# A change to a kernel

A Trainium2 kernel in raw Bass. Each change is traced through the code before it is run; then its result is given, and at the end why.

## The reference

~~~python
import numpy as np
import jax
import jax.numpy as jnp
def _softmax(x, axis=-1):
    return jax.nn.softmax(x, axis=axis)
def _gelu(x):
    return jax.nn.gelu(x, approximate=True)
def _silu(x):
    return jax.nn.silu(x)
def _sigmoid(x):
    return jax.nn.sigmoid(x)
def _layernorm(x, axis=-1, eps=1e-05):
    m = jnp.mean(x, axis=axis, keepdims=True)
    v = jnp.var(x, axis=axis, keepdims=True)
    return (x - m) / jnp.sqrt(v + eps)
def _scatter_add(tgt, idx, src, axis=0):
    return tgt.at[idx].add(src)
def _segment_sum(src, seg, n):
    return jax.ops.segment_sum(src, seg, n)
kernel_name = 'mk_recurrent_d1_jaxref_r8_1856e0'
def setup_inputs(seed: int=0):
    np.random.seed(seed)
    _w = jnp.asarray
    def _L0_attn_setup():
        import math
        import jax, jax.numpy as jnp
        import numpy as np
        N_HEADS = 32
        ALIBI_BIAS_MAX = 8
        def _alibi_slopes(n_heads, alibi_bias_max=8):
            _n = 2 ** math.ceil(math.log2(n_heads))
            m = jnp.arange(1, _n + 1, dtype=jnp.float32) * (alibi_bias_max / _n)
            slopes = 1.0 / jnp.power(2.0, m)
            if _n != n_heads:
                slopes = jnp.concatenate([slopes[1::2], slopes[::2]])[:n_heads]
            return slopes
        key = jax.random.key(seed)
        k1, k2, k3 = jax.random.split(key, 3)
        B, S, D = (1, 256, 512)
        x = jax.random.normal(k1, (B, S, D), dtype=jnp.float32)
        w_qkv = jax.random.normal(k2, (3 * D, D), dtype=jnp.float32) * 0.02
        b_qkv = jnp.zeros((3 * D,), dtype=jnp.float32)
        w_out = jax.random.normal(k3, (D, D), dtype=jnp.float32) * 0.02
        b_out = jnp.zeros((D,), dtype=jnp.float32)
        return {'x': x, 'w_qkv': w_qkv, 'b_qkv': b_qkv, 'w_out': w_out, 'b_out': b_out}
    _L0_attn_in = _L0_attn_setup()
    def _L0_ffn_setup():
        import jax, jax.numpy as jnp
        import numpy as np
        _TRIPLES = [(1, 2, 3), (1, 4, 5), (1, 7, 6), (2, 4, 6), (2, 5, 7), (3, 4, 7), (3, 6, 5)]
        def _oct_struct():
            S = np.zeros((8, 8, 8), np.float32)
            S[0, 0, 0] = 1.0
            for i in range(1, 8):
                S[0, i, i] = 1.0
                S[i, 0, i] = 1.0
                S[i, i, 0] = -1.0
            for a, b, c in _TRIPLES:
                for x, y, z in ((a, b, c), (b, c, a), (c, a, b)):
                    S[x, y, z] = 1.0
                    S[y, x, z] = -1.0
            return jnp.asarray(S)
        S_OCT = _oct_struct()
        N_EMBD = 512
        HIDDEN = 1366
        def ternary_dequant(W):
            scale = jnp.mean(jnp.abs(W))
            Wq = scale * jnp.clip(jnp.round(W / scale), -1.0, 1.0)
            return W + jax.lax.stop_gradient(Wq - W)
        def oct_ternary_linear(xp, W):
            Wq = ternary_dequant(W)
            M = jnp.einsum('jik,jod->koid', S_OCT, Wq)
            return jnp.einsum('...id,koid->...ko', xp, M)
        key = jax.random.key(seed)
        k1, k2, k3, k4 = jax.random.split(key, 4)
        B, T = (2, 256)
        d8, h8 = (N_EMBD // 8, HIDDEN // 8)
        std_in = 1.0 / np.sqrt(N_EMBD)
        std_h = 1.0 / np.sqrt(HIDDEN)
        return {'x': jax.random.normal(k1, (B, T, N_EMBD), jnp.float32), 'w_gate': jax.random.normal(k2, (8, h8, d8), jnp.float32) * std_in, 'w_up': jax.random.normal(k3, (8, h8, d8), jnp.float32) * std_in, 'w_down': jax.random.normal(k4, (8, d8, h8), jnp.float32) * std_h}
    _L0_ffn_in = _L0_ffn_setup()
    _d = {'L0_attn_x': _L0_attn_in['x'], 'L0_attn_w_qkv': _L0_attn_in['w_qkv'], 'L0_attn_b_qkv': _L0_attn_in['b_qkv'], 'L0_attn_w_out': _L0_attn_in['w_out'], 'L0_attn_b_out': _L0_attn_in['b_out'], 'L0_ffn_w_gate': _L0_ffn_in['w_gate'], 'L0_ffn_w_up': _L0_ffn_in['w_up'], 'L0_ffn_w_down': _L0_ffn_in['w_down']}
    _x0 = _d['L0_attn_x']
    _d['L0_attn_x'] = jax.random.normal(jax.random.fold_in(jax.random.key(seed), 1), (2, 1024, 512), dtype=_x0.dtype)
    del _x0
    return _d
def reference(L0_attn_x, L0_attn_w_qkv, L0_attn_b_qkv, L0_attn_w_out, L0_attn_b_out, L0_ffn_w_gate, L0_ffn_w_up, L0_ffn_w_down):
    def _L0_attn_ref(x, w_qkv, b_qkv, w_out, b_out):
        import math
        import jax, jax.numpy as jnp
        import numpy as np
        N_HEADS = 32
        ALIBI_BIAS_MAX = 8
        def _alibi_slopes(n_heads, alibi_bias_max=8):
            _n = 2 ** math.ceil(math.log2(n_heads))
            m = jnp.arange(1, _n + 1, dtype=jnp.float32) * (alibi_bias_max / _n)
            slopes = 1.0 / jnp.power(2.0, m)
            if _n != n_heads:
                slopes = jnp.concatenate([slopes[1::2], slopes[::2]])[:n_heads]
            return slopes
        B, S, D = x.shape
        H = N_HEADS
        hd = D // H
        qkv = jnp.einsum('bsd,od->bso', x, w_qkv) + b_qkv
        q, k, v = jnp.split(qkv, 3, axis=-1)
        q = q.reshape(B, S, H, hd)
        k = k.reshape(B, S, H, hd)
        v = v.reshape(B, S, H, hd)
        scale = 1.0 / math.sqrt(hd)
        scores = jnp.einsum('bqhd,bkhd->bhqk', q, k) * scale
        slopes = _alibi_slopes(H, ALIBI_BIAS_MAX)
        positions = jnp.arange(1 - S, 1, dtype=jnp.float32)
        alibi = slopes[:, None] * positions[None, :]
        scores = scores + alibi[None, :, None, :]
        causal = jnp.arange(S)[:, None] >= jnp.arange(S)[None, :]
        scores = jnp.where(causal[None, None, :, :], scores, jnp.float32(-1000000000.0))
        attn = jax.nn.softmax(scores, axis=-1)
        out = jnp.einsum('bhqk,bkhd->bqhd', attn, v).reshape(B, S, D)
        return jnp.einsum('bsd,od->bso', out, w_out) + b_out
    def _L0_ffn_ref(x, w_gate, w_up, w_down):
        import jax, jax.numpy as jnp
        import numpy as np
        _TRIPLES = [(1, 2, 3), (1, 4, 5), (1, 7, 6), (2, 4, 6), (2, 5, 7), (3, 4, 7), (3, 6, 5)]
        def _oct_struct():
            S = np.zeros((8, 8, 8), np.float32)
            S[0, 0, 0] = 1.0
            for i in range(1, 8):
                S[0, i, i] = 1.0
                S[i, 0, i] = 1.0
                S[i, i, 0] = -1.0
            for a, b, c in _TRIPLES:
                for x, y, z in ((a, b, c), (b, c, a), (c, a, b)):
                    S[x, y, z] = 1.0
                    S[y, x, z] = -1.0
            return jnp.asarray(S)
        S_OCT = _oct_struct()
        N_EMBD = 512
        HIDDEN = 1366
        def ternary_dequant(W):
            scale = jnp.mean(jnp.abs(W))
            Wq = scale * jnp.clip(jnp.round(W / scale), -1.0, 1.0)
            return W + jax.lax.stop_gradient(Wq - W)
        def oct_ternary_linear(xp, W):
            Wq = ternary_dequant(W)
            M = jnp.einsum('jik,jod->koid', S_OCT, Wq)
            return jnp.einsum('...id,koid->...ko', xp, M)
        B, T, D = x.shape
        xp = x.reshape(B, T, 8, D // 8)
        gate = oct_ternary_linear(xp, w_gate).reshape(B, T, -1)
        up = oct_ternary_linear(xp, w_up).reshape(B, T, -1)
        h = jax.nn.silu(gate) * up
        hp = h.reshape(B, T, 8, h.shape[-1] // 8)
        out = oct_ternary_linear(hp, w_down).reshape(B, T, D)
        return out
    x = L0_attn_x
    xn = _layernorm(x, axis=-1)
    s = _L0_attn_ref(xn, L0_attn_w_qkv, L0_attn_b_qkv, L0_attn_w_out, L0_attn_b_out)
    g = _silu(_L0_ffn_ref(xn, L0_ffn_w_gate, L0_ffn_w_up, L0_ffn_w_down))
    x = x + s * g
    return x
_drawn_inputs = setup_inputs
def setup_inputs(seed=0):
    import zlib
    import numpy as np
    out = dict(_drawn_inputs(seed))
    spreads = {'L0_attn_b_qkv': (0.0, 0.8), 'L0_attn_b_out': (0.0, 0.8)}
    factors = {'L0_attn_w_qkv': 8.0,
     'L0_attn_w_out': 8.0,
     'L0_ffn_w_gate': 5.778,
     'L0_ffn_w_up': 5.581,
     'L0_ffn_w_down': 5.571}
    for name, (base, spread) in spreads.items():
        noise = np.random.default_rng([zlib.crc32(name.encode()), seed]).standard_normal(out[name].shape)
        drawn = base * np.exp(spread * noise) if base else spread * noise
        out[name] = jnp.asarray(drawn.astype(out[name].dtype))
    for name, factor in factors.items():
        out[name] = (out[name] * factor).astype(out[name].dtype)
    return out
~~~

## The kernel

This version passes the check below. Parts that the changes do not touch are left out, as marked.

~~~python
import concourse.bass as bass
from concourse import mybir
from contextlib import ExitStack
B, S, D, H = 2, 1024, 512, 32
HD = D // H
T = B * S
P = 128
KT = D // P
CH = 512
NCH = T // CH
TT = CH // P
OC = 8
HO, DO = 1366 // OC, D // OC
HID = OC * HO
HT = -(-HID // P)
GRP = HO // 2
EPS = 1e-5
TRIPLES = [(1, 2, 3), (1, 4, 5), (1, 7, 6), (2, 4, 6), (2, 5, 7), (3, 4, 7), (3, 6, 5)]
QH = 4
NQ = H // QH
QUADS = B * NQ
KB = S // P
ROWS_QK = 3 * HD
ROWS_MAX = ROWS_QK + 3
ROWS_ALL = ROWS_MAX + 2
HALF = P // 2
PAIRS = QH // 2
# ... lines 28 to 35 left out
LOWEST = -3.0e38
X_SCALE = 256.0
H_SCALE = 2.0 ** -19
def octonion():
    by = [[None] * OC for _ in range(OC)]
# ... lines 41 to 55 left out
LN_STEPS = 4 + 4 + 1 + 4 + 4
# ... lines 57 to 59 left out
def max_tiles():
    out = []
    for half in range(2):
        for qb in range(4 * half, KB):
            keys = min(CH, P * (qb + 1) - CH * half)
            n = min(CH // keys, PAIRS)
            for pair in range(0, PAIRS, n):
                out += [(qb, u, pair, n, CH * half, keys) for u in range(2)]
            if half and keys == P:
                out[-1:] = [(qb, 1, pair, 1, CH * half, keys) for pair in range(PAIRS)]
    return out
def masked_tile(qb, k0, keys):
    return k0 + keys == (qb + 1) * P
# ... lines 73 to 76 left out
ROWS_AT = 5
# ... lines 78 to 83 left out
STEPS = steps()
NST = len(STEPS)
COLS = [sum(w for _, _, w in blocks) for _, blocks in STEPS]
DIAG = [n for n, (c, blocks) in enumerate(STEPS) if blocks[0][0] >= 4 * c]
ENDS = [max(n for n, st in enumerate(STEPS) if st[0] == c) for c in range(S // CH)]
# ... lines 89 to 92 left out
LAG = 3
PSLOTS = 5
LATE = [t % SLOTS for t in (QUADS - 3, QUADS - 2)]
def position(u, i):
    if isinstance(u, int) and u == 0:
        at = i - (i > ROWS_AT)
        return at, at % MRING
    if isinstance(u, int) and u == QUADS:
        return QUADS * NITEM - 1, (QUADS * NITEM - 1) % MRING
    return u * NITEM - 1 + i, (i - 1) % MRING
def interleave(first, ahead, lead):
    main = []
    for n in range(NST):
        if n >= LAG:
            main.append(("products", 0, n - LAG, 4 * COLS[n - LAG]))
        elif not first:
            main.append(("products", -1, NST + n - LAG, 4 * COLS[NST + n - LAG]))
        main += [("scores", 0, (n, pair), COLS[n] + P * len(STEPS[n][1]) * (n in DIAG)) for pair in range(2)]
    items = [(1, i) for i in range(LEAD, NITEM)] if ahead else []
    items += [(2, i) for i in (range(LEAD) if lead else [ROWS_AT])] if ahead else []
    cost = [PARTS_COST if i == ROWS_AT else MAXT[i - (i > ROWS_AT)][3] * MAXT[i - (i > ROWS_AT)][5] + 64 for _, i in items]
    whole, done, out, spent = sum(m[3] for m in main) * (1 if lead else LAST_PACE), 0, [], 0
    for m in main:
        out.append(m[:3])
        done += m[3]
        while items and (spent + cost[0] / 2) * whole <= done * (sum(cost) + spent):
            spent += cost.pop(0)
            out.append(("maximum", *items.pop(0)))
    return out + [("maximum", *x) for x in items]
def program(nc, x, w_qkv, b_qkv, w_out, b_out, w_gate, w_up, w_down, alibi, out):
    f32, f32r, bf16, f16, i32 = mybir.dt.float32, mybir.dt.float32r, mybir.dt.bfloat16, mybir.dt.float16, mybir.dt.int32
    ALU, ACT, AX = mybir.AluOpType, mybir.ActivationFunctionType, mybir.AxisListType
    q_scr = nc.dram_tensor("q_scr", [B, 2, D, S], f16, kind="Internal").ap()
    k_scr = nc.dram_tensor("k_scr", [B, 2, D, S], f16, kind="Internal").ap()
    c_scr = nc.dram_tensor("c_scr", [ROWS_MAX - ROWS_QK, PAIRS, S], f16, kind="Internal").ap()
# ... lines 128 to 130 left out
    r_scr = nc.dram_tensor("r_scr", [B, 2, NQ, QH, CH], f32, kind="Internal").ap()
# ... lines 132 to 134 left out
    with top:
        def alloc(stack, name, shape, dt):
            return stack.enter_context(nc.sbuf_tensor(name, shape, dt))
        def sem(name):
            return top.enter_context(nc.semaphore(name))
        psum = top.enter_context(nc.psum_tensor("psum", [P, 8, CH], f32))
# ... lines 141 to 144 left out
        causal = alloc(top, "causal", [P, 2, P], bf16)
        unit = alloc(top, "unit", [P, 2, P], bf16)
        exp_scale = alloc(top, "exp_scale", [P, 1], f32)
        ahead = alloc(top, "ahead", [P, CH], bf16)
        ones = alloc(top, "ones", [P, P], f32)
        primer = alloc(top, "primer", [P, 16], f32)
        OH = alloc(top, "OH", [P, KT, D], f32r)
# ... lines 152 to 158 left out
        MG = alloc(ffn, "MG", [P, KT, 2, HID], f16)
        MD = alloc(ffn, "MD", [P, HT, D], f16)
# ... lines 161 to 210 left out
        def pe_gated(pe, c, bank, free, beside):
            for t in range(HT):
                for w in range(2):
                    p, n = GU0 + 2 * t + w, hidden_rows(t)
                    free(c, p)
                    for kt in range(KT):
                        wt = MG[:, kt, w, t * P:t * P + n]
                        nc.tensor.matmul(bank(p)[0:n], wt, X16H[:, kt, :], start=(kt == 0), stop=False)
                        last = nc.tensor.matmul(bank(p)[0:n], wt, X16L[:, kt, :], start=False, stop=(kt == KT - 1))
                    last.then_inc(tile_done, 1)
                    beside(p)
            for t in range(TT):
                p, tok = DN0 + t, slice(t * P, (t + 1) * P)
                free(c, p)
                for k in range(HT):
# ... lines 226 to 228 left out
                    nc.tensor.matmul(bank(p), HHs[0:n, k, tok], MD[0:n, k, :], start=(k == 0), stop=False)
                    last = nc.tensor.matmul(bank(p), HLs[0:n, k, tok], MD[0:n, k, :], start=False, stop=(k == HT - 1))
                last.then_inc(tile_done, 1)
                beside(p)
        def act_gated(act, c, bank, beside):
# ... lines 234 to 237 left out
            for t in range(HT):
# ... lines 239 to 242 left out
                nc.scalar.activation(hid[t % NSIG][0:n], bank(p)[0:n], ACT.Sigmoid, scale=sig_scale[0:n, 0:1]).then_inc(sig_done, 1)
# ... lines 244 to 247 left out
            for t in range(TT):
# ... lines 249 to 252 left out
                nc.scalar.activation(hid[(HT + t) % NSIG][:], bank(p), ACT.Sigmoid, scale=ffn_scale[:, 0:1]).then_inc(sig_done, 1)
                beside(p)
        def dve_gated(dve, c, bank, beside):
            for t in range(HT):
                p, n, h = GU0 + 2 * t, hidden_rows(t), hid[t % NSIG]
                dve.wait_ge(sig_done, c * (HT + TT) + t + 1)
                nc.vector.tensor_tensor(h[0:n], bank(p)[0:n], h[0:n], ALU.mult).then_inc(evac_done, 1)
# ... lines 260 to 262 left out
                nc.vector.scalar_tensor_tensor(out=h[0:n], in0=bank(p + 1)[0:n], scalar=H_SCALE, in1=h[0:n],
                                               op0=ALU.mult, op1=ALU.mult).then_inc(evac_done, 1)
                beside(p + 1)
            for t in range(TT):
                dve.wait_ge(sig_done, c * (HT + TT) + HT + t + 1)
                dve.wait_ge(g_stored[t % 2], c * (TT // 2 * 16) + t // 2 * 16 + 16)
                nc.vector.scalar_tensor_tensor(out=g_stage[t % 2][:], in0=bank(DN0 + t), scalar=ffn_scale[:, 0:1],
# ... lines 270 to 281 left out
        with one:
            WH = alloc(one, "WH", [P, KT, 3 * D], f32r)
            WL = alloc(one, "WL", [P, KT, 3 * D], f32r)
            XH = alloc(one, "XH", [P, KT, CH], f32r)
            XL = alloc(one, "XL", [P, KT, CH], f32r)
# ... lines 287 to 315 left out
            c_rows = alloc(one, "c_rows", [P, (ROWS_MAX - ROWS_QK) * PAIRS * S // P], f16)
            squares = [MD[:, KT * i:KT * (i + 1), :].rearrange("p k d -> p (k d)").bitcast(bf16) for i in range(2)]
            bsquares = MD[:, 2 * KT, 0:2 * KT].bitcast(bf16)
            half = alloc(one, "half", [P, 3], f32)
# ... lines 320 to 325 left out
            RING = 6
# ... lines 327 to 333 left out
            def dve_normalise(dve, c, stage):
                base = c * LN_STEPS
# ... lines 336 to 346 left out
                if stage == 2:
                    dve.wait_ge(ln_step, base + 8)
                    nc.vector.tensor_scalar(var_eps[:], moments[:, :, 1], EPS, None, ALU.add).then_inc(ln_step, 1)
                if stage == 3:
                    dve.wait_ge(std_done, c + 1)
                    nc.vector.reciprocal(rstd0[:], std[:]).then_inc(ln_step, 1)
                    dve.wait_ge(ln_step, base + 10)
                    nc.vector.tensor_tensor(newton[:, 0], var_eps[:], rstd0[:], ALU.mult).then_inc(ln_step, 1)
                    dve.wait_ge(ln_step, base + 11)
                    nc.vector.scalar_tensor_tensor(out=newton[:, 1], in0=newton[:, 0], scalar=-0.5, in1=rstd0[:],
                                                   op0=ALU.mult, op1=ALU.mult).then_inc(ln_step, 1)
                    dve.wait_ge(ln_step, base + 12)
                    nc.vector.scalar_tensor_tensor(out=rstd[:], in0=newton[:, 1], scalar=1.5, in1=rstd0[:],
                                                   op0=ALU.add, op1=ALU.mult).then_inc(ln_step, 1)
                if stage == 4:
                    dve.wait_ge(ln_step, base + 13)
# ... lines 363 to 368 left out
            def pe_transpose(pe, c, kt):
                if kt >= 2:
                    pe.wait_ge(xl_done, c * 2 * KT + 2 * (kt - 1))
                for t in range(TT):
                    last = nc.tensor.transpose(banks[kt % 2][:, t * P:(t + 1) * P], xin[:, t, kt * P:(kt + 1) * P], identf[:])
                last.then_inc(xt_done, 1)
            def act_split(act, c, kt):
                act.wait_ge(xt_done, c * KT + kt + 1)
                nc.scalar.activation(XH[:, kt, :], banks[kt % 2], ACT.Identity).then_inc(xh_done, 1)
                nc.scalar.activation(X16H[:, kt, :], banks[kt % 2], ACT.Identity, scale=X_SCALE).then_inc(xh_done, 1)
# ... lines 379 to 392 left out
            def _(sp):
# ... lines 394 to 434 left out
            def _(pool):
# ... lines 436 to 438 left out
                nc.gpsimd.memset(causal[:], 0.0).then_inc(s_const, 1)
                nc.gpsimd.memset(unit[:], 0.0).then_inc(s_const, 1)
                nc.gpsimd.memset(ones[:], 1.0).then_inc(s_const, 1)
                nc.gpsimd.memset(ahead[:], 0.0).then_inc(s_const, 1)
                pool.wait_ge(s_const, 7)
                nc.gpsimd.affine_select(out=identf[:], in_=identf[:], compare_op=ALU.not_equal, fill=1.0, base=0,
                                        pattern=[[-1, P]], channel_multiplier=1).then_inc(s_const, 1)
                nc.gpsimd.affine_select(out=identb[:], in_=identb[:], compare_op=ALU.not_equal, fill=1.0, base=0,
                                        pattern=[[-1, P]], channel_multiplier=1).then_inc(s_const, 1)
                nc.gpsimd.affine_select(out=ident16[:], in_=ident16[:], compare_op=ALU.not_equal, fill=1.0, base=0,
                                        pattern=[[-1, P]], channel_multiplier=1).then_inc(s_const, 1)
                for u in range(2):
                    rows = slice(u * HALF, (u + 1) * HALF)
                    pool.wait_ge(s_const, 10 + 2 * u)
                    nc.gpsimd.affine_select(out=causal[rows], in_=causal[rows], compare_op=ALU.is_ge, fill=MASKED, base=0,
                                            pattern=[[HALF, 2], [-1, P]], channel_multiplier=1).then_inc(s_const, 1)
                    pool.wait_ge(s_const, 11 + 2 * u)
                    nc.gpsimd.affine_select(out=unit[rows], in_=unit[rows], compare_op=ALU.not_equal, fill=1.0, base=0,
                                            pattern=[[HALF, 2], [-1, P]], channel_multiplier=1).then_inc(s_const, 1)
                pool.wait_ge(s_const, 14)
                nc.gpsimd.affine_select(out=ahead[:], in_=ahead[:], compare_op=ALU.is_ge, fill=MASKED, base=CH - P,
                                        pattern=[[-1, CH]], channel_multiplier=1).then_inc(s_const, 1)
# ... lines 461 to 481 left out
            def _(act):
                def first(c, behind=lambda m: None):
                    for m in range(2 * KT):
                        act.wait_ge(tile_done, c * TILES + QK0 + m + 1)
                        act.wait_ge(q3_done, c * 2 * KT + m + 1)
                        nc.scalar.activation(rest[m % 2][:], bank_of(QK0 + m), ACT.Identity, bias=bs_col[:, m:m + 1],
                                             scale=qk_scale[:, m // KT:m // KT + 1]).then_inc(q1_done, 1)
# ... lines 489 to 495 left out
                def place_down(i):
                    for k in range(OC):
                        j, sign = OCT[k][i]
                        rows = slice(DO * (k % 2), DO * (k % 2 + 1))
                        nc.scalar.mul(MDn[rows, k // 2, i, :], dtern[rows, j, :], sign).then_inc(mdn_done, 1)
                def behind_first(m):
                    if m in TT_AT:
                        for n in range(2):
                            copy_ternary(2 * TT_AT.index(m) + n)
# ... lines 505 to 526 left out
                for w in range(2):
                    nc.scalar.activation(gtern[:, w].rearrange("p g j d -> p (g j d)"), GN[:, w].rearrange("p g j d -> p (g j d)"), ACT.Abs,
                                         accum_out=asum[0:GRP, w:w + 1]).then_inc(asum_done, 1)
                nc.scalar.activation(dtern[0:DO].rearrange("p j d -> p (j d)"), DN[0:DO].rearrange("p j d -> p (j d)"), ACT.Abs,
                                     accum_out=asum[0:DO, 2:3]).then_inc(asum_done, 1)
# ... lines 532 to 535 left out
                for i in range(2):
                    nc.scalar.activation(squares[i], wslot[i].rearrange("p t d -> p (t d)"), ACT.Square, accum_out=asum[:, 3 + i:4 + i]).then_inc(asum_done, 1)
                    nc.scalar.activation(bsquares[:, KT * i:KT * (i + 1)], bq_col[:, KT * i:KT * (i + 1)], ACT.Square,
                                         accum_out=asum[:, 5 + i:6 + i]).then_inc(asum_done, 1)
# ... lines 540 to 554 left out
                def copy_down(m):
                    rows = hidden_rows(m)
                    act.wait_ge(mdt_done, m + 1)
                    nc.scalar.activation(MD[0:rows, m, :], banks[m % 2][0:rows].bitcast(bf16)[:, 0:D], ACT.Identity).then_inc(md_done, 1)
# ... lines 559 to 564 left out
            def _(dve):
# ... lines 566 to 570 left out
                def qkv(c, behind=lambda m: None):
# ... lines 572 to 576 left out
                    for t in range(TT):
                        dve.wait_ge(tile_done, c * TILES + V0 + t + 1)
                        dve.wait_ge(v_stored[t % 2], c * (TT // 2 * 16) + t // 2 * 16 + 16)
                        nc.vector.tensor_tensor(v_stage[t % 2][:].rearrange("p (q d h) -> p q h d", q=NQ, h=QH),
                                                bank_of(V0 + t).rearrange("p (q h d) -> p q h d", q=NQ, h=QH),
                                                bv_row[:].rearrange("p (q h d) -> p q h d", q=NQ, h=QH), ALU.add).then_inc(evac_done, 1)
                def beside_of(c):
                    def beside(p):
                        if GU0 <= p < DN0:
                            t, up = divmod(p - GU0, 2)
                            if up and t in LN_AT:
                                dve_normalise(dve, c + 1, LN_AT.index(t))
# ... lines 589 to 613 left out
                link(nc.vector.tensor_scalar(root[:].bitcast(i32), bound[:].bitcast(i32), HALF_BIAS, None, ALU.add))
# ... lines 615 to 623 left out
                nc.vector.tensor_scalar(half[:], mean[:], 0.5, None, ALU.mult)
# ... lines 625 to 628 left out
                for w in range(2):
# ... lines 630 to 632 left out
                    nc.vector.scalar_tensor_tensor(out=gtern[:, w].rearrange("p g j d -> p (g j d)"),
                                                   in0=GN[:, w].rearrange("p g j d -> p (g j d)"), scalar=half[0:GRP, w:w + 1], in1=gneg,
                                                   op0=ALU.is_gt, op1=ALU.subtract).then_inc(tern_gu, 1)
                dve.wait_ge(bias_loaded, 32)
                def place_gate_up(k):
                    for i in range(OC):
                        j, sign = OCT[k][i]
                        rows = slice(DO * (i % 2), DO * (i % 2 + 1))
                        last = nc.vector.tensor_scalar(MG[rows, i // 2, :, k * HO:(k + 1) * HO], TTs[rows, :, j, :], sign, None, ALU.mult)
                    last.then_inc(mg_done, 1)
                def place_down(i):
                    for k in range(OC):
                        j, sign = OCT[k][i]
                        rows = slice(DO * (k % 2), DO * (k % 2 + 1))
                        nc.vector.tensor_scalar(MDn[rows, k // 2, i, :], dtern[rows, j, :], sign, None, ALU.mult).then_inc(mdn_done, 1)
                def behind(m):
                    if m == 1:
                        link(nc.vector.tensor_scalar(dneg, DN, nhalf[:, 2:3], None, ALU.is_lt))
                        nc.vector.scalar_tensor_tensor(out=dtern, in0=DN, scalar=half[:, 2:3], in1=dneg,
# ... lines 652 to 667 left out
            def _(pe):
                def free(c, p):
                    pe.wait_ge(evac_done, emptied(c, p))
                def qk(c, behind=lambda m: None):
                    pe.wait_ge(xl_done, c * 2 * KT + 2 * KT)
                    for m in range(2 * KT):
                        cols = slice(m * P, (m + 1) * P)
                        free(c, QK0 + m)
                        for kt in range(KT):
                            nc.tensor.matmul(bank_of(QK0 + m), WH[:, kt, cols], XH[:, kt, :], start=(kt == 0), stop=False)
                            nc.tensor.matmul(bank_of(QK0 + m), WH[:, kt, cols], XL[:, kt, :], start=False, stop=False)
                            last = nc.tensor.matmul(bank_of(QK0 + m), WL[:, kt, cols], XH[:, kt, :], start=False, stop=(kt == KT - 1))
                        last.then_inc(tile_done, 1)
                        behind(m)
                def v(c):
                    for t in range(TT):
                        tok, cols = slice(t * P, (t + 1) * P), slice(2 * D, 3 * D)
                        free(c, V0 + t)
                        for kt in range(KT):
                            nc.tensor.matmul(bank_of(V0 + t), XH[:, kt, tok], WH[:, kt, cols], start=(kt == 0), stop=False)
                            nc.tensor.matmul(bank_of(V0 + t), XH[:, kt, tok], WL[:, kt, cols], start=False, stop=False)
                            last = nc.tensor.matmul(bank_of(V0 + t), XL[:, kt, tok], WH[:, kt, cols], start=False, stop=(kt == KT - 1))
                        last.then_inc(tile_done, 1)
# ... lines 691 to 699 left out
                def transpose_weight(n):
                    og, kt, _, _ = weight(n)
# ... lines 702 to 707 left out
                    for t in range(TT):
                        last = nc.tensor.transpose(banks[2 + n % RING][:, t * P:(t + 1) * P], wslot[og][:, t, kt * P:(kt + 1) * P], identf[:])
                    last.then_inc(wt_done, 1)
# ... lines 711 to 723 left out
                def transpose_ternary(m):
# ... lines 725 to 727 left out
                    for n in range(2 * TT_AT.index(m), 2 * TT_AT.index(m) + 2):
# ... lines 729 to 731 left out
                        dst = banks[n % 2].bitcast(bf16)
                        for jj in range(OC // 2):
                            for g in range(2):
                                at = (jj * 2 + g) * (GRP + 1)
                                for r in range(2):
                                    last = nc.tensor.transpose(dst[DO * r:DO * (r + 1), at:at + GRP],
                                                               gtern[:, w, g, jq * (OC // 2) + jj, :], identb[0:GRP, 0:GRP])
                        last.then_inc(tt_done, 1)
# ... lines 740 to 743 left out
                def transpose_down(m):
                    if m >= 2:
                        pe.wait_ge(md_done, m - 1)
                    dst = banks[m % 2].bitcast(bf16)
                    for k in range(OC // 2):
                        last = nc.tensor.transpose(dst[0:hidden_rows(m), k * P:(k + 1) * P],
                                                   mdn[:, k, m * P:m * P + hidden_rows(m)], identb[:])
                    last.then_inc(mdt_done, 1)
# ... lines 752 to 772 left out
        with two:
# ... lines 774 to 780 left out
            Qs, Ks = ([x[:, i] for x in QKs] for i in range(2))
            spare = [alloc(two, f"spare{i}", [P, KT, CH], f32) for i in range(3)]
            Vs = [alloc(two, f"Vs{i}", [P, KB, 2 * QH * HD], f32) for i in range(SLOTS)]
            probs = [alloc(two, f"probs{i}", [P, QH, CH], f32) for i in range(PSLOTS - 1)]
            probs.append(X16[:].rearrange("p a k t -> p (a k t)").bitcast(f32).rearrange("p (h t) -> p h t", h=QH))
            mx = [alloc(two, f"mx{i}", [P, 2, PAIRS, KB], f32) for i in range(2)]
            mx2 = [alloc(two, f"mx2{i}", [P, 2, PAIRS, KB // 2], f32) for i in range(2)]
            mshown = [alloc(two, f"mshown{i}", [P, CH], bf16) for i in range(2)]
            mparts = alloc(two, "mparts", [P, 3, 2, PAIRS * KB], f16)
            mrows = alloc(two, "mrows", [2 * QH * KB, P], f16)
            osum = [alloc(two, f"osum{i}", [P, CH], f32) for i in range(2)]
            late = [QKs[i][:].rearrange("p a h t -> p (a h t)").bitcast(f32).rearrange("p (k t) -> p k t", k=KT) for i in LATE + [(QUADS - 1) % SLOTS]]
            num = [chunk_room[0][:], chunk_room[1][:], chunk_room[2][:], probs[2][:]]
            rec = [spare[1][:], spare[2][:]]
            gate = [spare[0][:]] + late
            v_room = [Vs[i][:].rearrange("p k c -> p (k c)").rearrange("p (t d) -> p t d", d=D) for i in LATE]
            xhalf = [[x[:, t:t + 2, :] for t in (0, 2)] for x in (chunk_room[3], probs[0], probs[1])]
            xhalf.insert(1, v_room)
            xres = [[x[t // 2][:, t % 2, :] for t in range(TT)] for x in xhalf]
            q_ones = sem("q_ones")
            v_ones = sem("v_ones")
            stacked = [sem(f"stacked{i}") for i in range(SLOTS)]
            max_filled = sem("max_filled")
            max_read = sem("max_read")
            max_step = sem("max_step")
            m_stacked = sem("m_stacked")
            parts_filled = sem("parts_filled")
            s_filled = sem("s_filled")
            exp_done = sem("exp_done")
            pv_done = sem("pv_done")
            o_copied = sem("o_copied")
            o_stored = [sem(f"o_stored{i}") for i in range(2)]
            bo_loaded = sem("bo_loaded")
            den_loaded = sem("den_loaded")
            den_done = sem("den_done")
            rec_stored = sem("rec_stored")
            num_loaded = [sem(f"num_loaded{i}") for i in range(NCH)]
            rec_loaded = [sem(f"rec_loaded{i}") for i in range(2)]
            tok_loaded = [sem(f"tok_loaded{i}") for i in range(NCH)]
            att_done = sem("att_done")
            ah_done = sem("ah_done")
            al_done = sem("al_done")
            proj_done = sem("proj_done")
            proj_read = sem("proj_read")
            gated_done = sem("gated_done")
            fin_done = sem("fin_done")
# ... lines 827 to 830 left out
            s_bank = [psum[:, 0:2, :], psum[:, 2:4, :]]
            m_bank = [banks[4], banks[5], banks[7]]
# ... lines 833 to 848 left out
            def _(sp):
                def load(t, s, free):
                    if free:
                        sp.wait_ge(s_filled, (t - SLOTS) * (2 * NST) + 2 * NST)
                    b, hq = t // NQ, t % NQ
                    for dst, scr, split in ((Qs, q_scr, 0), (Ks, k_scr, HD)):
                        heads = scr[bass.ds(b, 1), :, bass.ds(hq * (QH * HD), QH * HD)].rearrange("a r (p u d) t -> u r d (a p) t", u=2, d=HD)
                        for u in range(2):
                            twice = dst[s][u * HALF + split:u * HALF + split + 2 * HD]
# ... lines 858 to 860 left out
                            sp.dma_start(dst[s][u * HALF + once:u * HALF + once + HD], heads[u, 0]).then_inc(stacked[s], 16)
                    slopes = alibi[bass.ds(hq * QH, QH)].rearrange("(p u) r t -> u r p t", u=2)
                    for u in range(2):
                        sp.dma_start(Ks[s][u * HALF + ROWS_QK:u * HALF + ROWS_ALL], slopes[u]).then_inc(stacked[s], 16)
                    if free:
                        sp.wait_ge(pv_done, (t - SLOTS) * NST + NST + PSLOTS)
                    sp.dma_start(Vs[s][:, :, 0:QH * HD], v_scr[bass.ds(b * S, S), bass.ds(hq * (QH * HD), QH * HD)].rearrange("(k p) c -> p k c", p=P)
                                 ).then_inc(stacked[s], 16)
                def maximum(t, s):
                    sp.wait_ge(max_read, position(t + 1, ROWS_AT)[0] + 1 + MRING)
                    for u in range(2):
                        sp.dma_start(Qs[s][u * HALF + ROWS_MAX:u * HALF + ROWS_ALL], mrows[u * QH * KB:(u + 1) * QH * KB]).then_inc(m_stacked, 16)
# ... lines 873 to 876 left out
                def step(t, s, ahead, lead):
# ... lines 878 to 881 left out
                    if ahead:
                        maximum(t + 1, (s + 1) % SLOTS)
                for i in range(SLOTS):
                    for u in range(2):
                        sp.dma_start(Qs[i][u * HALF + ROWS_QK:u * HALF + ROWS_MAX], c_scr).then_inc(q_ones, 16)
# ... lines 887 to 892 left out
                with sp.Fori(0, (QUADS - 4) // SLOTS) as g:
                    for s in range(SLOTS):
                        step(g * SLOTS + s + 1, (s + 1) % SLOTS, True, True)
                step(QUADS - 3, LATE[0], True, True)
# ... lines 897 to 902 left out
                def reciprocals(c):
# ... lines 904 to 906 left out
                    for kt in range(KT):
                        src = r_scr[c // 2, c % 2, 2 * kt:2 * kt + 2].rearrange("u h t -> (u h) t").unsqueeze(1)
                        sp.dma_start(rec[c % 2][:, kt], src.to_broadcast([2 * QH, HD, CH])).then_inc(rec_loaded[c % 2], 16)
# ... lines 910 to 928 left out
                step(QUADS - 2, LATE[1], True, False)
                sp.wait_ge(s_filled, (QUADS - 1) * (2 * NST))
                inverted(0)
                reciprocals(0)
                store(QUADS - 2, 1)
# ... lines 934 to 937 left out
                store(QUADS - 1, 0)
                sp.wait_ge(pv_done, (QUADS - 1) * NST + PSLOTS)
                residuals(1)
                sp.wait_ge(o_stored[0], QUADS * 16 + 16)
                denominators(2)
                sums(2)
                store(QUADS - 1, 1)
                inverted(2)
                sp.wait_ge(o_stored[1], QUADS * 16 + 16)
# ... lines 947 to 954 left out
                for c in range(NCH):
                    for t in range(TT):
                        if c < NCH - 1:
                            sp.wait_ge(fin_done, c * TT + t + 1)
                        else:
                            sp.wait_ge(last_done, t + 1)
                        sp.dma_start(outf[c * CH + t * P:c * CH + (t + 1) * P, :], xres[c][t]).then_inc(fin_stored, 16)
                sp.wait_ge(fin_stored, NCH * TT * 16)
            @block.gpsimd
            def _(pool):
                for n, (ring, count) in enumerate(((exp_done, 2), (max_read, MRING), (pv_done, PSLOTS), (m_stacked, 32),
                                                   (o_stored[0], 16), (o_stored[1], 16))):
                    nc.gpsimd.memset(primer[:, n:n + 1], 0.0).then_inc(ring, count)
                nc.gpsimd.memset(mparts[:, 2], 0.0).then_inc(parts_filled, 1)
                for i in range(SLOTS):
                    nc.gpsimd.memset(Vs[i][:, :, QH * HD:], 1.0).then_inc(v_ones, 1)
                pool_gated(pool, LAST)
                for c in range(NCH - 1):
                    for t in range(TT):
                        pool.wait_ge(gated_done, c * TT + t + 1)
                        nc.gpsimd.tensor_tensor(xres[c][t], gate[c][:, t, :], xres[c][t], ALU.add).then_inc(fin_done, 1)
            @block.scalar
            def _(act):
                def step(t, first, beside=lambda n: None):
                    for n in range(NST):
                        for pair in range(2):
                            act.wait_ge(s_filled, t * (2 * NST) + 2 * n + pair + 1)
                            act.wait_ge(pv_done, t * NST + n + 1)
                            nc.scalar.activation(probs[n % PSLOTS][:, 2 * pair:2 * pair + 2, 0:COLS[n]], s_bank[pair][:, :, 0:COLS[n]],
                                                 ACT.Exp, scale=exp_scale[:, 0:1]).then_inc(exp_done, 1)
                        if n == LAG - 2 and not first:
                            copy_out(t - 1, 1, ENDS[1])
                        if n == ENDS[0] + LAG - 1:
                            copy_out(t, 0, ENDS[0])
                        beside(n)
                def copy_out(t, c, n):
                    act.wait_ge(pv_done, t * NST + n + 1 + PSLOTS)
# ... lines 992 to 1001 left out
                for t in range(1, QUADS - 1):
                    step(t, False)
                step(QUADS - 1, False, lambda n: high(0) if n == NST - 2 else None)
                copy_out(QUADS - 1, 1, ENDS[1])
                for c in range(1, NCH):
                    high(c)
            @block.vector
            def _(dve):
                def read_max(t, i, s):
                    at, bank = position(t, i)
                    dve.wait_ge(max_filled, at + 1)
                    if i == ROWS_AT:
                        dve.wait_ge(m_stacked, t * 32)
                        nc.vector.tensor_copy(mrows[:], m_bank[bank][0:2 * QH * KB, 0:P // 2].bitcast(f16)).then_inc(max_read, 1)
                        return
                    qb, u, pair, n, k0, keys = MAXT[i - (i > ROWS_AT)]
                    dst = mx[s][:, u, pair:pair + n, qb:qb + 1] if k0 == 0 else mx2[s][:, u, pair:pair + n, qb - 4:qb - 3]
                    if n == 1 and masked_tile(qb, k0, keys):
                        dve.wait_ge(s_const, CONSTS)
                        dve.wait_ge(max_read, at - 1 + MRING)
                        nc.vector.tensor_tensor_reduce(out=mshown[at % 2][:, 0:keys], in0=m_bank[bank][:, 0:keys], in1=ahead[:, CH - keys:], scale=1.0,
                                                       scalar=LOWEST, op0=ALU.add, op1=ALU.max, accum_out=dst.rearrange("p h q -> p (h q)")
                                                       ).then_inc(max_read, 1)
                        return
                    nc.vector.tensor_reduce(dst, m_bank[bank][:, 0:n * keys].rearrange("p (n k) -> p n k", n=n), AX.X, ALU.max
                                            ).then_inc(max_read, 1)
                def parts(t, s):
                    dve.wait_ge(max_read, position(t, NITEM - 1)[0] + 1 + MRING)
                    back = mx[s][:].rearrange("p u h q -> p (u h) q")[:, :, 4:8]
                    nc.vector.tensor_tensor(back, back, mx2[s][:].rearrange("p u h q -> p (u h) q"), ALU.max).then_inc(max_step, 1)
                    found = mx[s][:].rearrange("p u h q -> p u (h q)")
                    high, low = (mparts[:, 0:2, r, :] for r in range(2))
                    dve.wait_ge(max_step, t * MSTEP + 1)
                    nc.vector.tensor_scalar(high, found, -1.0 / M_SCALE, None, ALU.mult).then_inc(max_step, 1)
                    dve.wait_ge(max_step, t * MSTEP + 2)
                    nc.vector.scalar_tensor_tensor(out=low, in0=found, scalar=-1.0 / M_SCALE, in1=high, op0=ALU.mult,
                                                   op1=ALU.subtract).then_inc(max_step, 1)
                def beside(p):
                    for t, i in early_beside(p):
                        read_max(t, i, t)
                        if (t, i) == (0, NITEM - 1):
# ... lines 1043 to 1047 left out
                for t in range(2, QUADS):
# ... lines 1049 to 1051 left out
                read_max(QUADS, ROWS_AT, 0)
# ... lines 1053 to 1067 left out
                def finish(c):
                    dve.wait_ge(tok_loaded[c], (1 + TT // 2) * 16)
                    for t in range(TT):
# ... lines 1071 to 1074 left out
                        nc.vector.tensor_tensor(osum[t % 2][:], banks[TT * (c % 2) + t], bo_row[:], ALU.add).then_inc(proj_read, 1)
                        dve.wait_ge(proj_read, n + 1)
                        nc.vector.tensor_tensor(gate[c][:, t, :], osum[t % 2][:], gate[c][:, t, :], ALU.mult).then_inc(gated_done, 1)
                        if c == NCH - 1:
                            dve.wait_ge(gated_done, n + 1)
                            nc.vector.tensor_tensor(xres[c][t], gate[c][:, t, :], xres[c][t], ALU.add).then_inc(last_done, 1)
# ... lines 1081 to 1089 left out
                for c in range(2):
                    dve.wait_ge(o_stored[c], QUADS * 16 + 16)
# ... lines 1092 to 1096 left out
            @block.tensor
            def _(pe):
                def fill_max(t, i, s):
                    at, bank = position(t, i)
                    if i == 0:
                        if isinstance(t, int) and t == 0:
                            pe.wait_ge(q_ones, SLOTS * 2 * 16)
                        pe.wait_ge(stacked[s], stack_uses(t, s))
                    pe.wait_ge(max_read, at + 1)
                    if i == ROWS_AT:
                        if isinstance(t, int) and t == 1:
                            pe.wait_ge(parts_filled, 1)
                        pe.wait_ge(max_step, t * MSTEP)
                        nc.tensor.transpose(m_bank[bank][0:3 * QH * KB, 0:P // 2].bitcast(f16), mparts[:].rearrange("p u r n -> p (u r n)"), ident16[:]
                                            ).then_inc(max_filled, 1)
                        return
                    qb, u, pair, n, k0, keys = MAXT[i - (i > ROWS_AT)]
                    masked = masked_tile(qb, k0, keys) and n > 1
                    rows, half = slice(u * HALF, u * HALF + ROWS_MAX), slice(u * HALF, (u + 1) * HALF)
                    tile = m_bank[bank][:, 0:n * keys].rearrange("p (n k) -> p n k", n=n)
                    for hh in range(n):
                        last = nc.tensor.matmul(tile[:, hh, :], Qs[s][rows, pair + hh, qb * P:(qb + 1) * P], Ks[s][rows, pair + hh, k0:k0 + keys],
                                                start=(hh == 0), stop=not masked and hh == n - 1)
                    if masked:
                        for r in range(2):
                            last = nc.tensor.matmul(tile[:, :, keys - P:], unit[half, r], causal[half, r].unsqueeze(1).to_broadcast([HALF, n, P]),
                                                    start=False, stop=(r == 1))
                    last.then_inc(max_filled, 1)
                def scores(t, n, pair, s):
                    c, blocks = STEPS[n]
                    if n == 0 and pair == 0:
                        pe.wait_ge(m_stacked, t * 32 + 64)
                    pe.wait_ge(exp_done, t * (2 * NST) + 2 * n + pair + 1)
                    for kb, at, cols in blocks:
                        for u in range(2):
                            rows = slice(u * HALF, u * HALF + ROWS_ALL)
                            last = nc.tensor.matmul(s_bank[pair][:, u, at:at + cols], Ks[s][rows, pair, kb * P:(kb + 1) * P],
                                                    Qs[s][rows, pair, (c + 1) * CH - cols:(c + 1) * CH], start=(at == 0), stop=n not in DIAG)
                    if n in DIAG:
                        apart = max(blocks[-1][1] // P, 1)
                        for r in range(2):
                            for u in range(2):
                                half = slice(u * HALF, (u + 1) * HALF)
                                squares = s_bank[pair][:, u, :].rearrange("p (a q) -> p a q", q=P)[:, 0:(len(blocks) - 1) * apart + 1:apart, r * HALF:(r + 1) * HALF]
                                last = nc.tensor.matmul(squares, causal[half, r], unit[half, 0, 0:HALF].unsqueeze(1).to_broadcast([HALF, len(blocks), HALF]),
                                                        start=False, stop=(r == 1))
                    last.then_inc(s_filled, 1)
                def products(t, n, s):
                    c, blocks = STEPS[n]
                    pe.wait_ge(exp_done, t * (2 * NST) + 2 * n + 2 + 2)
                    if blocks[0][0] == 0 and not (isinstance(t, int) and t == 0 and c == 0):
                        pe.wait_ge(o_copied, t * 2 + c)
                    for kb, at, cols in blocks:
                        for h in range(QH):
                            last = nc.tensor.matmul(pv_bank[32 * h:32 * h + 32, CH - cols:CH], Vs[s][:, kb, h::QH],
                                                    probs[n % PSLOTS][:, h, at:at + cols], start=(kb == 0), stop=(kb == 4 * c + 3))
                    last.then_inc(pv_done, 1)
                def step(t, s, ahead, lead):
                    for kind, a, b in interleave(isinstance(t, int) and t == 0, ahead, lead):
                        if kind == "scores":
                            scores(t, *b, s)
                        elif kind == "products":
                            products(t + a, b, (s + a) % SLOTS)
                        else:
                            fill_max(t + a, b, (s + a) % SLOTS)
                def free(c, p):
                    if p - GU0 >= FRING:
# ... lines 1164 to 1171 left out
                for t in range(1, QUADS - 2):
                    step(t, t % SLOTS, True, True)
                step(QUADS - 2, LATE[1], True, False)
                step(QUADS - 1, (QUADS - 1) % SLOTS, False, False)
                for n in range(NST - LAG, NST):
                    products(QUADS - 1, n, (QUADS - 1) % SLOTS)
                for c in range(NCH):
                    if c == 1:
                        pe.wait_ge(o_copied, 2 * QUADS)
                        pe.wait_ge(max_read, position(QUADS, ROWS_AT)[0] + 1 + MRING)
                    pe.wait_ge(al_done, c * KT + KT)
                    high, low = AH[c % 2], AL[c % 2]
                    for t in range(TT):
                        tok, bank = slice(t * P, (t + 1) * P), banks[TT * (c % 2) + t]
                        if c >= 2:
                            pe.wait_ge(proj_read, (c - 2) * TT + t + 1)
                        for kt in range(KT):
                            nc.tensor.matmul(bank, high[:, kt, tok], OH[:, kt, :], start=(kt == 0), stop=False)
                            nc.tensor.matmul(bank, high[:, kt, tok], OL[:, kt, :], start=False, stop=False)
                            last = nc.tensor.matmul(bank, low[:, kt, tok], OH[:, kt, :], start=False, stop=(kt == KT - 1))
                        last.then_inc(proj_done, 1)
def alibi_parts():
# ... lines 1194 to 1198 left out
    for _ in range(3):
# ... lines 1200 to 1217 left out
~~~

## The check

Each version is built for the chip and then run in the instruction-level simulator with its race detector on. The run must end, and the outputs must be finite and agree with the reference within bounds. A version can fail by a data race, a semaphore race, a deadlock, NaN or inf, wrong values, a read of memory that it has not written, or a refusal by the build. The simulator fills memory that was never written with NaN and refuses most reads of bytes that still belong to an earlier tile.

## Change 1, to the kernel above

~~~diff
--- before.py
+++ after.py
@@ -107,7 +107,7 @@
             main.append(("products", 0, n - LAG, 4 * COLS[n - LAG]))
         elif not first:
             main.append(("products", -1, NST + n - LAG, 4 * COLS[NST + n - LAG]))
-        main += [("scores", 0, (n, pair), COLS[n] + P * len(STEPS[n][1]) * (n in DIAG)) for pair in range(2)]
+        main += [("scores", 0, (n, pair), COLS[n]) for pair in range(2)]
     items = [(1, i) for i in range(LEAD, NITEM)] if ahead else []
     items += [(2, i) for i in (range(LEAD) if lead else [ROWS_AT])] if ahead else []
     cost = [PARTS_COST if i == ROWS_AT else MAXT[i - (i > ROWS_AT)][3] * MAXT[i - (i > ROWS_AT)][5] + 64 for _, i in items]
@@ -807,6 +807,7 @@
             parts_filled = sem("parts_filled")
             s_filled = sem("s_filled")
             exp_done = sem("exp_done")
+            zeroed = sem("zeroed")
             pv_done = sem("pv_done")
             o_copied = sem("o_copied")
             o_stored = [sem(f"o_stored{i}") for i in range(2)]
@@ -969,6 +970,15 @@
                 for i in range(SLOTS):
                     nc.gpsimd.memset(Vs[i][:, :, QH * HD:], 1.0).then_inc(v_ones, 1)
                 pool_gated(pool, LAST)
+                for t in range(QUADS):
+                    for n in DIAG:
+                        blocks = STEPS[n][1]
+                        pool.wait_ge(exp_done, t * (2 * NST) + 2 * n + 2 + 2)
+                        for _, at, _ in blocks:
+                            square = probs[n % PSLOTS][:, :, at:at + P]
+                            last = nc.gpsimd.affine_select(out=square, in_=square, compare_op=ALU.is_ge, fill=0.0, base=0,
+                                                           pattern=[[0, QH], [1, P]], channel_multiplier=-1)
+                        last.then_inc(zeroed, 1)
                 for c in range(NCH - 1):
                     for t in range(TT):
                         pool.wait_ge(gated_done, c * TT + t + 1)
@@ -1131,19 +1141,14 @@
                         for u in range(2):
                             rows = slice(u * HALF, u * HALF + ROWS_ALL)
                             last = nc.tensor.matmul(s_bank[pair][:, u, at:at + cols], Ks[s][rows, pair, kb * P:(kb + 1) * P],
-                                                    Qs[s][rows, pair, (c + 1) * CH - cols:(c + 1) * CH], start=(at == 0), stop=n not in DIAG)
-                    if n in DIAG:
-                        apart = max(blocks[-1][1] // P, 1)
-                        for r in range(2):
-                            for u in range(2):
-                                half = slice(u * HALF, (u + 1) * HALF)
-                                squares = s_bank[pair][:, u, :].rearrange("p (a q) -> p a q", q=P)[:, 0:(len(blocks) - 1) * apart + 1:apart, r * HALF:(r + 1) * HALF]
-                                last = nc.tensor.matmul(squares, causal[half, r], unit[half, 0, 0:HALF].unsqueeze(1).to_broadcast([HALF, len(blocks), HALF]),
-                                                        start=False, stop=(r == 1))
+                                                    Qs[s][rows, pair, (c + 1) * CH - cols:(c + 1) * CH], start=(at == 0), stop=True)
                     last.then_inc(s_filled, 1)
                 def products(t, n, s):
                     c, blocks = STEPS[n]
-                    pe.wait_ge(exp_done, t * (2 * NST) + 2 * n + 2 + 2)
+                    if n in DIAG:
+                        pe.wait_ge(zeroed, t * len(DIAG) + DIAG.index(n) + 1)
+                    else:
+                        pe.wait_ge(exp_done, t * (2 * NST) + 2 * n + 2 + 2)
                     if blocks[0][0] == 0 and not (isinstance(t, int) and t == 0 and c == 0):
                         pe.wait_ge(o_copied, t * 2 + c)
                     for kb, at, cols in blocks:
~~~

### Trace

1. The diff in order.
- `interleave`: the cost of a "scores" entry loses `P * len(STEPS[n][1])` on DIAG steps. Only the placement of `fill_max` items among the PE work can move.
- A new semaphore `zeroed`.
- GpSimd: after `pool_gated(pool, LAST)`, a loop over 16 quads and the DIAG steps. Each waits on `exp_done`, runs `affine_select` in place on `probs[n % PSLOTS][:, :, at:at + P]`, and increments `zeroed`.
- PE `scores`: the causal matmuls into `s_bank` are removed, and the score matmuls all have `stop=True`.
- PE `products`: DIAG steps wait on `zeroed` instead of `exp_done`.

2. Shapes. QUADS = 2 * 8 = 16. `steps()` is left out, so NST is not formed from print. The old mask view, `0:(len(blocks)-1)*apart+1:apart`, with `apart = max(blocks[-1][1] // P, 1)`, covers column 0 and the last block's `at` when a step has at most two blocks. The new squares start at each `at`, so the same columns are covered.

3. Is the new mask the right way round? The score output puts keys on partitions (`Ks[..., kb*P:(kb+1)*P]` is stationary) and queries on columns, from `(c+1)*CH - cols`. For a diagonal block, the first P columns are queries of block kb. The select value is 0 - p + j, kept when >= 0, meaning query >= key. Key 0, query 0 is kept; key 127, query 0 gets 0.0; key 5, query 9 is kept. The old mask used `causal` with query on partitions and condition query - key >= 0, the same triangle. Pattern `[[0, QH],[1, P]]` matches [P, 4, 128].

4. Engine legality: `probs` is SBUF fp32, the fifth slot an fp32 view of `X16`. GpSimd never touches PSUM here, and `affine_select` in place is already used on `identf` and `causal`.

5. Are the PSUM flags still sound? For a DIAG step of two blocks, the first (`at == 0`) starts and clears the bank's bits; the second has `start=False` on other columns, whose bits are clear, so it overwrites. The Trainium skill's PSUM page says the last flag has no observable effect, so the early `stop=True` changes no data. `u` selects separate banks.

6. Does `s_filled` still cover both row halves? The last matmul is now u = 1 of the last block. The Trainium skill's TensorE page states that MATMULs complete in program order, so the increment covers u = 0 too.

7. Semaphore values. `exp_done` is primed to 2. For t = 0, n = 0 the pool waits for 4: both pairs of step 0. For general t, it waits for `t*2*NST + 2n + 4`, both exps of step n and all earlier ones, from one FIFO engine. The pool increments `zeroed` once per (t, DIAG n); PE waits for `t*len(DIAG) + index + 1`: 1 for the first, `16*len(DIAG)` for the last. Sole incrementer, monotone.

8. With two blocks only the second select increments. Could the first still run? Each Q7 core takes its share of the second after its share of the first, and completion needs all eight cores. Both selects keep every partition on its own core, so the increment implies both. The two squares are disjoint.

9. Slot reuse: ScalarE writes `probs[n % PSLOTS]` after `pv_done >= t*NST + n + 1`, primed with 5, so products of five steps earlier are done. Those products, if DIAG, waited on `zeroed`, so the pool is out of the slot. The end-of-kernel loads into `probs[0..2]` replace data PE also read; their waits are partly left out.

10. Can the pool block the chain? `pool_gated(LAST)` precedes quad 0 there. The PE and ScalarE starts of quad 0 are left out, so that order is not judged further. The final adds wait on `gated_done`, whose producers follow attention, so putting the zeroing before them creates no cycle. Between quads PE stalls on the pool, the pool on exp, exp on older `pv_done`: step n's exp needs only products n-5, while PE issues products n-3 after scores n-1. No circle.

11. `interleave`: item order is unchanged; only pacing moves. `fill_max` still appears in the order of `position`, which the DVE follows. Items of quad t+2 come last in the list, behind the quad t+1 items, so they remain well after the early products of t-1 that free a slot. Closed.

12. What does exp see now? Formerly a masked square got `MASKED` before exp. Now ScalarE evaluates exp on the raw score minus the row maximum, and that maximum is still taken over causal keys only: `fill_max` adds `causal`, and the DVE adds `ahead`. So a future key may exceed the maximum. By how much?

13. The ALiBi slope of head 0 is 2^-0.25 = 0.841, growing with key position. In a diagonal square, query 0 and key 127 differ by 127 * 0.841 = 106.8 in favour of the future key. Head 1: 127 * 0.707 = 89.8. fp32 exp overflows above about 88.7. Noise: q and k entries have std near 0.16 * sqrt(512) = 3.6, so scores have std about 3.6^2 * 4 / 4 = 13. Over 2 batches, 8 blocks and many rows of head 0, differences above 88.7 are unavoidable, some well above 120. `probs` is fp32 with no clamp, and `exp_scale` must restore the true score. So ScalarE writes +inf into `probs` on any schedule, starting with quad 0, step 0, which holds head 0.

14. Does the inf reach the output? `affine_select` selects rather than multiplies, so every such element becomes exactly 0.0 before `products` reads it. Valid elements have arguments at or below about 0. Denominators come from the ones columns of `Vs` over cleaned probs. The final output would be finite and correct. The inf exists in ScalarE's output and is read by GpSimd. An inf on the way is itself listed as a failure.

15. Weighing: ordering, slots, orientation and flags all close. What remains is certain on every schedule: exp of unmasked future scores overflows to inf in an intermediate at the first diagonal step. Whether that is tolerated because the select discards it is the only uncertainty. The forecast is failure by inf on the way, with a pass as the alternative.

Verdict before the run: it produces NaN or inf (chance of passing: 36 in 100).

### Result

The version produced NaN or inf.

~~~text
NonfiniteError: dt.float32@psum_set:[[4096, 128], [1, 1024]]_acted has 324 nonfinite elements, 0.2471923828125%
~~~

## Trying a fix

Steps 12 and 13 found it: `psum_set` over 128 partitions and 1024 columns is one `s_bank[pair]` read by `ACT.Exp`; 324 of 131072 results, 0.2472%, overflow. The repair caps DIAG arguments on ScalarE before `Exp`; GpSimd still zeroes and `scores` stays free of mask matmuls.

~~~diff
--- before.py
+++ after.py
@@ -809,4 +809,5 @@
             exp_done = sem("exp_done")
             zeroed = sem("zeroed")
+            capped = sem("capped")
             pv_done = sem("pv_done")
             o_copied = sem("o_copied")
@@ -991,6 +992,13 @@
                             act.wait_ge(s_filled, t * (2 * NST) + 2 * n + pair + 1)
                             act.wait_ge(pv_done, t * NST + n + 1)
-                            nc.scalar.activation(probs[n % PSLOTS][:, 2 * pair:2 * pair + 2, 0:COLS[n]], s_bank[pair][:, :, 0:COLS[n]],
-                                                 ACT.Exp, scale=exp_scale[:, 0:1]).then_inc(exp_done, 1)
+                            if first and n == 0 and pair == 0:
+                                nc.scalar.mul(primer[:, 15:16], exp_scale[:, 0:1], -1.0).then_inc(capped, 1)
+                                act.wait_ge(capped, 1)
+                            dst, src, by = probs[n % PSLOTS][:, 2 * pair:2 * pair + 2, 0:COLS[n]], s_bank[pair][:, :, 0:COLS[n]], exp_scale[:, 0:1]
+                            if n in DIAG:
+                                nc.scalar.activation(dst, src, ACT.Relu, scale=-1.0).then_inc(capped, 1)
+                                act.wait_ge(capped, t * 2 * len(DIAG) + 2 * DIAG.index(n) + pair + 2)
+                                src, by = dst, primer[:, 15:16]
+                            nc.scalar.activation(dst, src, ACT.Exp, scale=by).then_inc(exp_done, 1)
                         if n == LAG - 2 and not first:
                             copy_out(t - 1, 1, ENDS[1])
~~~

`Relu` of the negated score, then `Exp` with the negated scale, gives exp(min(score, 0)): at most 1 for future keys, unchanged for causal ones except a maximum rounded slightly above 0. `capped` counts 1 plus two per DIAG step, each waited for at once. Risks are a left-out use of column 15 of `primer`, a coarse row maximum, and an ordering fault between GpSimd and the slots that the inf hid. A pass is likelier than not. Chance of passing: 77 in 100.

The patched version stopped with an error in the simulator.

~~~text
RuntimeError: I-8188: start=False matmul into psum outside an open accumulation group in that PSUM bank (none started, already stopped, or the data belongs to another group): missing start=True?
~~~

### A second try, on top of the first

The first try's cause held, and its fault is gone: the run now passes the first `Exp` and meets a second fault of change 1 that the inf hid. The message names a `start=False` matmul into `psum` with no open group in its bank. In `scores`, the change gives every block `stop=True`. A DIAG step with two blocks starts at `at == 0`, stops there, then sends its second block with `start=False` into the same bank after that group has closed. The kernel above kept the group open with `stop=n not in DIAG` and stopped it in the removed causal matmuls. The repair stops at the step's last block, once in each `u` bank. `fill_max` and `products` keep their own flags.

~~~diff
--- before.py
+++ after.py
@@ -1150,5 +1150,5 @@
                             rows = slice(u * HALF, u * HALF + ROWS_ALL)
                             last = nc.tensor.matmul(s_bank[pair][:, u, at:at + cols], Ks[s][rows, pair, kb * P:(kb + 1) * P],
-                                                    Qs[s][rows, pair, (c + 1) * CH - cols:(c + 1) * CH], start=(at == 0), stop=True)
+                                                    Qs[s][rows, pair, (c + 1) * CH - cols:(c + 1) * CH], start=(at == 0), stop=(kb == blocks[-1][0]))
                     last.then_inc(s_filled, 1)
                 def products(t, n, s):
~~~

Each bank now gets one group per step: opened at `at == 0`, closed by the block whose `kb` is `blocks[-1][0]`. A single-block step still stops at once. The second block writes other columns, whose bits are clear, so it overwrites as before. Closing on part of the columns is what `products` and the old causal matmuls also did. Left are faults both errors hid: an ordering between GpSimd and the slots, or a clash over column 15 of `primer`. Chance of passing: 80 in 100.

The patched version passed the check.

The pass confirms cap and single stop together; no run tested the second try's hunk without the cap, and the patched version was not run on a chip. Both faults are gone: on DIAG steps the arguments of `Exp` are capped at 0, so long as `exp_scale` is positive, and each bank's group closes at its last block. The cap removes the inf itself. The moved stop changes no value, as step 5 says of the flag, so that half only meets the check's rule. It gives up one `Relu` pass per pair on DIAG steps, with a wait. The block counts, the sign of `exp_scale`, `first` at quad 0 and column 15 of `primer` were guesses at left-out lines; a separate tile would avoid the last.

## Why change 1 failed

The deciding rule is the simulator's, by the first message: an activation result may not be nonfinite, even where a later `affine_select` with `fill=0.0` discards it. Before the change, the `causal` matmuls lowered future scores before `Exp`.

The second message gives the simulator's other rule, as the message puts it: a `start=False` matmul like the one here needs an open accumulation group in its bank. Before the change, the score matmuls of a DIAG step left the group open by `stop=n not in DIAG`, and the `causal` matmuls closed it by `stop=(r == 1)`.

On a chip, the select would likely replace each such value by 0.0 before `products` reads it, leaving the output finite (not run).

The trace in hindsight. The forecast was right. Steps 12 and 13 decided it: the maximum covers causal keys only, and the ALiBi gain alone passes the overflow limit. Recounted: 0.841 and 0.707; 106.8 and 89.8; weights of std 0.16 give q and k about 3.6 and scores about 13; first Pool wait 4. Steps 2 and 5 took at most two blocks per diagonal step, and step 11 the slot count, from left-out lines; step 13's "must restore the true score" was an inference about `exp_scale`, whose definition is not printed. Step 5 argued from the data alone: the early `stop=True` changes no value, but the check refuses the next `start=False`, so step 15 was wrong to count the flags as closed and to call the fate of the inf the only uncertainty. The first result settles step 15's doubt: an inf that a later select discards is still refused. The patched version keeps the Pool loop and its waits, so its pass bears out steps 7 to 10 in the simulator.

To carry over. When a causal mask moves from before an Exp to after it, bound the exponent of the masked elements against the maximum actually subtracted, positional bias included, since the simulator checks the activation's own result even if a later select discards it. When the removed matmuls also closed an accumulation group, move the stop to the last matmul that remains of that group in each bank.
